# A change to a kernel

A Trainium2 kernel in raw Bass for eight cores. Each change is traced through the code before it is run; then its result is given, and at the end why.

## The inputs

From the reference program:

~~~python
kernel_name = 'mk_seq_postln_d1_jaxref_1024_51e3da'
def setup_inputs(seed: int = 0):
    np.random.seed(seed)
    _w = jnp.asarray
    def _L0_attn_setup():
        import jax, jax.numpy as jnp
        import numpy as np
        from jax import lax
        BATCH, LENGTH, D_MODEL = (2, 2048, 1024)
        D_STATE, D_CONV, D_INNER = (16, 4, 2048)
        key = jax.random.key(seed)
        ks = jax.random.split(key, 9)
        s = 0.02
        return {'x': jax.random.normal(ks[0], (BATCH, LENGTH, D_MODEL), jnp.float32), 'W_in': jax.random.normal(ks[1], (D_MODEL, 2 * D_INNER), jnp.float32) * s, 'conv_w': jax.random.normal(ks[2], (D_INNER, 1, D_CONV), jnp.float32) * s, 'conv_b': jax.random.normal(ks[3], (D_INNER,), jnp.float32) * s, 'W_xproj': jax.random.normal(ks[4], (D_INNER, 2 * D_STATE), jnp.float32) * s, 'W_dt': jax.random.normal(ks[5], (D_INNER, D_INNER), jnp.float32) * s, 'b_dt': jax.random.normal(ks[6], (D_INNER,), jnp.float32) * s, 'A_log': jnp.log(jnp.arange(1, D_STATE + 1, dtype=jnp.float32)), 'D_param': jnp.ones((D_INNER,), jnp.float32), 'W_out': jax.random.normal(ks[7], (D_INNER, D_MODEL), jnp.float32) * s}
    _L0_attn_in = _L0_attn_setup()
    def _L0_ffn_setup():
        import jax, jax.numpy as jnp
        import numpy as np
        TOP_K = 2
        key = jax.random.key(seed)
        ks = jax.random.split(key, 8)
        B, S, D = (2, 2048, 1024)
        N_r, N_s = (16, 2)
        u = jax.random.normal(ks[0], (B, S, D), dtype=jnp.float32)
        centroids = jax.random.normal(ks[1], (N_r, D), dtype=jnp.float32)
        expert_biases = jnp.zeros((N_r,), dtype=jnp.float32)
        Wr = jax.random.normal(ks[2], (N_r, D, D), dtype=jnp.float32) * (1.0 / np.sqrt(D))
        br = jax.random.normal(ks[3], (N_r, D), dtype=jnp.float32) * 0.01
        Ws = jax.random.normal(ks[4], (N_s, D, D), dtype=jnp.float32) * (1.0 / np.sqrt(D))
        bs = jax.random.normal(ks[5], (N_s, D), dtype=jnp.float32) * 0.01
        return {'u': u, 'centroids': centroids, 'expert_biases': expert_biases, 'Wr': Wr, 'br': br, 'Ws': Ws, 'bs': bs}
    _L0_ffn_in = _L0_ffn_setup()
    _d = {
        "L0_attn_x": _L0_attn_in["x"],
        "L0_attn_W_in": _L0_attn_in["W_in"],
        "L0_attn_conv_w": _L0_attn_in["conv_w"],
        "L0_attn_conv_b": _L0_attn_in["conv_b"],
        "L0_attn_W_xproj": _L0_attn_in["W_xproj"],
        "L0_attn_W_dt": _L0_attn_in["W_dt"],
        "L0_attn_b_dt": _L0_attn_in["b_dt"],
        "L0_attn_A_log": _L0_attn_in["A_log"],
        "L0_attn_D_param": _L0_attn_in["D_param"],
        "L0_attn_W_out": _L0_attn_in["W_out"],
        "L0_ffn_centroids": _L0_ffn_in["centroids"],
        "L0_ffn_expert_biases": _L0_ffn_in["expert_biases"],
        "L0_ffn_Wr": _L0_ffn_in["Wr"],
        "L0_ffn_br": _L0_ffn_in["br"],
        "L0_ffn_Ws": _L0_ffn_in["Ws"],
        "L0_ffn_bs": _L0_ffn_in["bs"],
    }
    _x0 = _d["L0_attn_x"]
    _d["L0_attn_x"] = jax.random.normal(jax.random.fold_in(jax.random.key(seed), 1), (4, 4096, 1024), dtype=_x0.dtype)
    del _x0
    return _d
~~~

## The kernel

This version passes the check below. Parts that the changes do not touch are left out, as marked.

~~~python
import contextlib
import numpy as np
import concourse.bass as bass
import concourse.mybir as mybir
from concourse.bass_utils import run_bass_kernel_spmd
F32 = mybir.dt.float32
BF16 = mybir.dt.bfloat16
I32 = mybir.dt.int32
ALU = mybir.AluOpType
AF = mybir.ActivationFunctionType
AX = mybir.AxisListType
D = 1024
C2 = 2048
NST = 16
TV = 4096
TA = 256
NCH = TV // TA
UW = 2 * TA
NU = 128
CT = C2 // 128
DT = D // 128
NEXP = 16
EPS = 1e-5
SPLIT = 11
NTX = 2 * SPLIT
NJX = 2 * NTX * 128 // 256
NBX = (2 * NTX * 128 + 16 * 255) // 256
NX = 3
NCV = 2
NDT = 2
RD = 10
RU = 12
RB = 4
RY = 6
RS = 3
RG = 3
LAG = 3
POOL_N = (2, 5, 8, 11, 14)
def tasks_at(nk, pk, k, u):
    out = []
    t = k + 1
    if t < nk:
        if u < 64 and u % 8 == 1:
            out.append(("xi", t, u // 8, 2))
        if u < 64 and u % 8 == 5:
            out.append(("cv", t, u // 8, 2))
        if u == 66:
            out.append(("bc", t, 0, 2))
        if k >= 0 and u >= 72 and (u - 72) % 7 == 0:
            out.append(("dt", t, (u - 72) // 7, 1))
    if k == 0 and u % 16 == 8 and u < 112:
        out.append(("dt", 0, u // 16 + 1, 2))
    if t < nk:
        if k >= 0 and u >= 69 and (u - 69) % 7 == 0 and u < 125:
            out.append(("dt", t, (u - 69) // 7, 0))
        if k < 0 and u == 69:
            out.append(("dt", t, 0, 2))
        if t >= pk and u == 124:
            out.append(("rs", t, 0, 2))
    if k >= pk and u in (10, 26, 42, 58, 74, 89, 109):
        out.append(("rs", k, (10, 26, 42, 58, 74, 89, 109).index(u) + 1, 2))
    return out
class Plan:
    def __init__(self, nk, pk):
        self.nk, self.pk = nk, pk
        self.use, self.step, self.slot = {}, {}, {}
        self.seq = {"x": [], "cv": [], "dt": []}
        self.at = []
        for g in range((nk + 1) * NU):
            ts = tasks_at(nk, pk, g // NU - 1, g % NU)
            self.at.append(ts)
            for kind, k, p, part in ts:
                key = (kind, k, p)
                if key not in self.use:
                    self.use[key] = len(self.use)
                    r = {"xi": "x", "rs": "x", "cv": "cv", "dt": "dt"}.get(kind)
                    if r:
                        self.slot[key] = len(self.seq[r])
                        self.seq[r].append(key)
                self.step[key] = g
        self.n = nk * NU
        self.r0 = pk * NU
        self.cd, self.cp = [], []
        d = q = 0
        for i in range(self.n):
            self.cd.append(d)
            self.cp.append(q)
            if i >= self.r0:
                if i % NST in POOL_N:
                    q += 1
                else:
                    d += 1
        self.nd, self.np = d, q
        self.hslot, self.hprev, held = [], [], {}
        for i in range(self.n):
            b = i % 5 if i < self.r0 else 3 + self.cp[i] % 2 if i % NST in POOL_N else self.cd[i] % 3
            self.hslot.append(b)
            self.hprev.append(held.get(b))
            held[b] = i
def build_nc():
# ... lines 101 to 103 left out
    dm = lambda n, s, t, k="ExternalInput": nc.dram_tensor(n, s, t, kind=k).ap()
# ... lines 105 to 136 left out
    PP = es.enter_context(nc.psum_tensor("PP", [128, 4096], F32))
    pb = [PP[:, i * 512:(i + 1) * 512] for i in range(8)]
    S = lambda n: es.enter_context(nc.semaphore(n))
# ... lines 140 to 160 left out
    s_mm = S("s_mm")
    s_ev = S("s_ev")
    s_halo = S("s_halo")
    s_u = S("s_u")
    s_xib = S("s_xib")
    s_e = S("s_e")
    s_d = S("s_d")
    s_sr = S("s_sr")
    s_dA = S("s_dA")
    s_keep = S("s_keep")
    s_ln = S("s_ln")
    s_first = S("s_first")
    s_fp = S("s_fp")
    s_put = S("s_put")
    s_b0 = [S(f"s_b0{i}") for i in range(2)]
    s_dbu = S("s_dbu")
    s_scan = S("s_scan")
    s_du = S("s_du")
# ... lines 179 to 229 left out
    def program(R, pl):
        esF = contextlib.ExitStack()
        NK, PK = pl.nk, pl.pk
        NN, R0 = pl.n, pl.r0
        USE, SLOT, STEP = pl.use, pl.slot, pl.step
        NPAIR = 8 * (NK - PK)
        NTT = 2 * (NK - PK)
        TCAP = NTT * 128
        NBLK = (2 * TCAP + 16 * 255) // 256
        NJ = 2 * TCAP // 256
        ids_hbm = ids_hbm_x[0:NEXP * TCAP // 2]
        sid128 = es.enter_context(nc.sbuf_tensor(f"sid128{R}", [128, 128], F32))
        sf = lambda n, s, t: esF.enter_context(nc.sbuf_tensor(n + R, s, t))
        colt = sf("colt", [128, 3 * CT + NST], F32)
        negA = sf("negA", [128, NST], F32)
# ... lines 245 to 251 left out
        xib = [sf(f"xib{i}", [128, CT * TA], BF16) for i in range(2)]
        u_b = [sf(f"u{i}", [128, UW], F32) for i in range(RU)]
        d_b = [sf(f"d{i}", [128, UW], F32) for i in range(RD)]
        du = [sf(f"du{i}", [128, UW], F32) for i in range(2)]
        dBu = [sf(f"dBu{i}", [128, UW], F32) for i in range(RB)]
        ym = [sf(f"ym{i}", [128, UW], F32) for i in range(RY)]
        hS = [sf(f"hS{i}", [128, UW], F32) for i in range(2)]
        sres = [sf(f"sres{i}", [128, UW], F32) for i in range(RS)]
        g_b = [sf(f"g{i}", [128, UW], BF16) for i in range(RG)]
        bcl = [sf(f"bcl{i}", [128, UW], F32) for i in range(NST)]
        b0 = [sf(f"b0{i}", [128, NST], F32) for i in range(2)]
        e0 = sf("e0", [128, RD * 2 * NST], F32)
        fpart = sf("fpart", [128, 4 * NST], F32)
        first = [sf(f"first{i}", [128, 2 * NST], F32) for i in range(2)]
        bcst = [sf(f"bcst{i}", [32, TA], F32) for i in range(2)]
        carry = sf("carry", [128, 2 * NU], F32)
# ... lines 268 to 272 left out
        half = lambda ap: ap.rearrange("p (c t) -> p c t", t=TA)
        rest = lambda ap: half(ap)[:, :, 1:TA]
        pairs = lambda ap: ap.rearrange("p (n c) -> p n c", c=2)
        decay = pb[0:2]
        hP = pb[2:5]
        yP = pb[5]
        dense = pb[6:8]
        def h_at(i):
            b = pl.hslot[i]
            return hP[b] if b < 3 else hS[b - 3][:]
        def ym_wait(e, i):
            if i % NST in POOL_N:
                e.wait_ge(s_ymp, pl.cp[i] + 1)
            else:
                e.wait_ge(s_ymd, pl.cd[i] + 1)
        def pool_front(ge):
            cast = lambda dst, src, sem: ge.dma_start(out=dst, in_=src).then_inc(sem, 16)
# ... lines 290 to 307 left out
            def make_dbu(i):
                q, n = i // NST, i % NST
                if n == 0:
                    ge.wait_ge(s_du, q + 1)
                ge.wait_ge(s_bc[n], 16 * (i // NU + 1))
                if i >= RB:
                    ge.wait_ge(s_scan, i - RB + 1)
                ge.tensor_tensor(rest(dBu[i % RB][:]), rest(du[q % 2][:]),
                                 bcl[n][:, 1:TA].rearrange("p (o t) -> p o t", o=1).broadcast_to([128, 2, TA - 1]),
                                 ALU.mult).then_inc(s_dbu, 1)
            def make_ym(i):
                ge.wait_ge(s_scan, i + 1)
                if i - R0 >= RY:
                    ge.wait_ge(s_ya, i - R0 - RY + 1)
                ge.tensor_tensor(half(ym[i % RY][:]), half(h_at(i)),
                                 bcl[i % NST][:, TA:].rearrange("p (o t) -> p o t", o=1).broadcast_to([128, 2, TA]),
                                 ALU.mult).then_inc(s_ymp, 1)
            make_dbu(0)
            make_dbu(1)
            for i in range(NN):
                if i + 2 < NN:
                    make_dbu(i + 2)
                j = i - 2
                if j >= R0 and j % NST in POOL_N:
                    make_ym(j)
# ... lines 333 to 343 left out
        def sp_front(sy):
            act = [[] for _ in range((NK + 1) * NU + NU)]
            sy.dma_start(out=sid128[:], in_=id128f).then_inc(s_const, 16)
            sy.dma_start(out=colt[:], in_=cols).then_inc(s_const, 16)
            def load_x(k):
# ... lines 349 to 370 left out
            def load_wcv(j):
                kind, k, p = pl.seq["cv"][j]
                if j >= NCV:
                    sy.wait_ge(s_mm, USE[pl.seq["cv"][j - NCV]] + 1)
                if k == 0:
                    sy.wait_ge(c_cv[p // 4], 16)
                sy.dma_start(out=wcv[j % NCV][:], in_=cv_bf[p]).then_inc(s_wcv[j % NCV], 16)
            def load_wdt(j):
                kind, k, p = pl.seq["dt"][j]
                if j >= NDT:
                    sy.wait_ge(s_mm, USE[pl.seq["dt"][j - NDT]] + 1)
                if k == 0:
                    sy.wait_ge(c_dt[p // 2], 16)
                sy.dma_start(out=wdt[j % NDT][:], in_=Wd_bf[p]).then_inc(s_wdt[j % NDT], 16)
            def store_bc(k):
                sy.wait_ge(s_ev, USE[("bc", k, 0)] + 1)
                sy.dma_start(out=bc_hbm[k], in_=bcst[k % 2][:]).then_inc(s_bcw, 16)
                sy.dma_start(out=b0_hbm[k:k + 1, :].rearrange("o n -> n o"),
                             in_=bcst[k % 2][0:NST, 0:1]).then_inc(s_bcw, 16)
            def load_b0(k):
                sy.wait_ge(s_bcw, 32 * (k + 1))
                if k >= 2:
                    sy.wait_ge(s_first, 8 * (k - 1))
                sy.dma_start(out=b0[k % 2][:],
                             in_=b0_hbm[k:k + 1, :].broadcast_to([128, NST])).then_inc(s_b0[k % 2], 16)
            def load_bc(k, n):
# ... lines 397 to 402 left out
                if k >= PK:
                    sy.dma_start(out=bcl[n][:].rearrange("p (j t) -> p j t", t=TA),
                                 in_=bc_hbm[k].rearrange("(j n) t -> n j t", n=NST)[n:n + 1]
                                 .broadcast_to([128, 2, TA])).then_inc(s_bc[n], 16)
                else:
                    sy.dma_start(out=bcl[n][:, 0:TA],
                                 in_=bc_hbm[k][n:n + 1, :].broadcast_to([128, TA])).then_inc(s_bc[n], 16)
            def store_g(r):
                k, p = PK + r // 8, r % 8
                sy.wait_ge(s_gate, r + 1)
                sy.dma_start(out=g_sp[k - PK][:, p * UW:(p + 1) * UW], in_=g_b[r % RG][:]).then_inc(s_gst[r % RG], 16)
            act[0].append((load_x, 0))
            for j in range(len(pl.seq["x"])):
# ... lines 416 to 419 left out
                act[50 if j < NDT else STEP[pl.seq["dt"][j - NDT]] + 1].append((load_wdt, j))
            act[64].append((load_x, 1))
            for k in range(NK):
                act[k * NU + 71].append((store_bc, k))
                act[k * NU + 73].append((load_b0, k))
                if k + 2 < NK:
                    act[(k + 1) * NU + 112].append((load_x, k + 2))
                for n in range(NST):
                    act[k * NU + (76 if k == 0 else 116 + n)].append((load_bc, k, n))
            for r in range(NPAIR):
                act[NU + R0 + NST * (r + 1) + 8].append((store_g, r))
            for todo in act:
                for f, *a in todo:
                    f(*a)
        def pe_front(te):
            def run(kind, k, p, part):
                key = (kind, k, p)
                t = USE[key]
                b = dense[t % 2]
                if part != 1 and t >= 2:
                    te.wait_ge(s_ev, t - 1)
                if kind in ("xi", "rs"):
                    j = SLOT[key]
# ... lines 443 to 468 left out
                if kind == "dt":
                    j = SLOT[key]
                    te.wait_ge(s_xib, 8 * (k + 1))
                    te.wait_ge(s_wdt[j % NDT], 16 * (j // NDT + 1))
                    for c in ((0, 1) if part == 2 else (part,)):
# ... lines 474 to 478 left out
                if part != 0:
                    mm.then_inc(s_mm, 1)
            def sum_y(i):
                q, n = i // NST, i % NST
                r = (i - R0) // NST
                ym_wait(te, i)
                if n == 0 and r >= 1:
                    te.wait_ge(s_gate, r)
                mm = te.matmul(yP, sid128[:], ym[i % RY][:], start=(n == 0), stop=(n == NST - 1))
                if n == 0:
                    te.wait_ge(s_u, q + 1)
                    for c in range(2):
                        ct = 2 * (q % 8) + c
                        mm = te.matmul(yP[:, c * TA:(c + 1) * TA], diagD[:, ct * 128:(ct + 1) * 128],
# ... lines 493 to 504 left out
        def act_front(se):
            se.wait_ge(s_const, 32)
            se.activation(out=negA[:], in_=Alog, func=AF.Exp).then_inc(s_expA, 1)
            se.wait_ge(s_negA, 1)
            se.wait_ge(s_init, 2)
            def evac(key):
                kind, k, p = key
                t = USE[key]
                b = dense[t % 2]
                q = 8 * k + p
                se.wait_ge(s_mm, t + 1)
                if kind == "xi":
                    if k >= 1:
                        se.wait_ge(s_mm, USE[("cv", k - 1, p)] + 1)
                        se.wait_ge(s_halo, k + 1)
                    se.activation(out=xr3[:, 2 * p:2 * p + 2, 3:3 + TA], in_=half(b),
                                  func=AF.Copy).then_inc(s_ev, 1)
                if kind == "cv":
                    if q >= RU:
                        se.wait_ge(s_du, q - RU + 1)
                        i = NST * (q - RU)
                        if i >= R0:
                            se.wait_ge(s_ya, i - R0 + 1)
                        se.wait_ge(s_xib, q - RU + 1)
                    for c in range(2):
                        ct = 2 * p + c
                        ins = se.activation(out=u_b[q % RU][:, c * TA:(c + 1) * TA],
                                            in_=b[:, c * TA:(c + 1) * TA],
                                            func=AF.Identity, bias=cvb_c[:, ct:ct + 1])
                    ins.then_inc(s_ev, 1)
                if kind == "bc":
                    if k >= 2:
                        se.wait_ge(s_bcw, 32 * (k - 1))
                    se.activation(out=bcst[k % 2][:], in_=b[0:32, 0:TA], func=AF.Copy).then_inc(s_ev, 1)
                    if k + 1 < NK:
                        se.wait_ge(s_mm, USE[("cv", k, 7)] + 1)
                        se.activation(out=xr3[:, :, 0:3], in_=xr3[:, :, TA:TA + 3],
                                      func=AF.Copy).then_inc(s_halo, 1)
                if kind == "dt":
                    if q >= RD:
                        se.wait_ge(s_du, q - RD + 1)
                        se.wait_ge(s_dA, NST * (q - RD + 1))
                    for c in range(2):
                        ct = 2 * p + c
                        ins = se.activation(out=d_b[q % RD][:, c * TA:(c + 1) * TA],
                                            in_=b[:, c * TA:(c + 1) * TA],
                                            func=AF.Exp, bias=bdt_c[:, ct:ct + 1])
                    ins.then_inc(s_ev, 1)
                    se.wait_ge(s_ev, t + 1)
                    se.activation(out=d_b[q % RD][:], in_=d_b[q % RD][:], func=AF.Ln,
                                  bias=1.0).then_inc(s_ln, 1)
                    se.wait_ge(s_ln, SLOT[key] + 1)
                    for c in range(2):
                        ins = se.activation(out=pairs(e0[:, (q % RD) * 32:(q % RD + 1) * 32])[:, :, c],
                                            in_=negA[:], func=AF.Exp,
                                            scale=d_b[q % RD][:, c * TA:c * TA + 1])
                    ins.then_inc(s_d, 1)
                if kind == "rs":
                    r = 8 * (k - PK) + p
                    if r >= RS:
                        se.wait_ge(s_gate, r - RS + 1)
                    se.activation(out=sres[r % RS][:], in_=b, func=AF.Copy).then_inc(s_ev, 1)
            def silu_u(q):
                se.wait_ge(s_ev, USE[("cv", q // 8, q % 8)] + 1)
                se.activation(out=u_b[q % RU][:], in_=u_b[q % RU][:], func=AF.Silu).then_inc(s_u, 1)
            def cast_u(q):
                k, p = q // 8, q % 8
                if k >= 2:
                    se.wait_ge(s_mm, USE[("dt", k - 2, 7)] + 1)
                se.wait_ge(s_u, q + 1)
                se.activation(out=xib[k % 2][:, p * UW:(p + 1) * UW], in_=u_b[q % RU][:],
                              func=AF.Copy).then_inc(s_xib, 1)
            def silu_res(r):
                se.wait_ge(s_ev, USE[("rs", PK + r // 8, r % 8)] + 1)
                se.activation(out=sres[r % RS][:], in_=sres[r % RS][:], func=AF.Silu).then_inc(s_sr, 1)
            def make_decay(i):
                q, n = i // NST, i % NST
                if n == 0:
                    se.wait_ge(s_d, SLOT[("dt", q // 8, q % 8)] + 1)
                if i >= 2:
                    se.wait_ge(s_scan, i - 1)
                se.activation(out=rest(decay[i % 2]), in_=rest(d_b[q % RD][:]), func=AF.Exp,
                              scale=negA[:, n:n + 1]).then_inc(s_dA, 1)
            def put_first(i):
                q, n = i // NST, i % NST
                if n == 0:
                    se.wait_ge(s_first, q + 1)
                if i >= RB:
                    se.wait_ge(s_scan, i - RB + 1)
                se.activation(out=half(dBu[i % RB][:])[:, :, 0:1],
                              in_=first[q % 2][:, 2 * n:2 * n + 2].rearrange("p (c o) -> p c o", o=1),
                              func=AF.Copy).then_inc(s_put, 1)
            def keep_carry(i):
                se.wait_ge(s_scan, i + 1)
                c = 2 * (i % NU)
                se.activation(out=carry[:, c:c + 2].rearrange("p (c o) -> p c o", o=1),
                              in_=half(h_at(i))[:, :, TA - 1:TA], func=AF.Copy).then_inc(s_keep, 1)
            for g in range((NK + 1) * NU):
                k, u = g // NU - 1, g % NU
                i = g - NU
                if i == 0:
                    make_decay(0)
                    put_first(0)
                    put_first(1)
                if i >= 0 and i + 1 < NN:
                    make_decay(i + 1)
                if i >= 0 and i + 2 < NN:
                    put_first(i + 2)
                if i >= 1:
                    keep_carry(i - 1)
                if g >= LAG:
                    for kind, tk, p, part in pl.at[g - LAG]:
                        if part != 0:
                            evac((kind, tk, p))
                if k + 1 < NK and u < 65 and u % 16 == 0 and u > 0:
                    q = 8 * (k + 1) + 2 * (u // 16 - 1)
                    silu_u(q)
                    silu_u(q + 1)
                if k >= PK and u % 16 == 0 and u > 0:
                    silu_res(8 * (k - PK) + u // 16)
                if k + 1 < NK and u < 65 and u % 16 == 0 and u > 0:
                    cast_u(q)
                    cast_u(q + 1)
                if k + 1 >= PK and k + 1 < NK and u == 127:
                    silu_res(8 * (k + 1 - PK))
            keep_carry(NN - 1)
        def dve_front(ve):
            ve.memset(xr3[:, :, 0:3], 0.0).then_inc(s_halo, 1)
            for b in range(2):
                ve.memset(half(decay[b])[:, :, 0:1], 0.0)
            ve.memset(carry[:], 0.0).then_inc(s_init, 1)
            ve.wait_ge(s_expA, 1)
            ve.tensor_scalar_mul(negA[:], negA[:], -1.0).then_inc(s_negA, 1)
            for ct in range(CT):
                dg = ve.tensor_scalar(diagD[:, ct * 128:(ct + 1) * 128], sid128[:], Dp_c[:, ct:ct + 1], None, ALU.mult)
            dg.then_inc(s_init, 1)
            ve.wait_ge(s_init, 2)
            def make_du(q):
                ve.wait_ge(s_u, q + 1)
                ve.wait_ge(s_d, SLOT[("dt", q // 8, q % 8)] + 1)
                if q >= 2:
                    ve.wait_ge(s_dbu, NST * (q - 1))
                ve.tensor_tensor(du[q % 2][:], d_b[q % RD][:], u_b[q % RU][:], ALU.mult).then_inc(s_du, 1)
            def make_first(q):
                k = q // 8
                ve.wait_ge(s_b0[k % 2], 16 * (k // 2 + 1))
                if q >= 8:
                    ve.wait_ge(s_keep, NST * (q - 7))
                if q >= 2:
                    ve.wait_ge(s_put, NST * (q - 1))
                ve.tensor_tensor(fpart[:, 0:32], e0[:, (q % RD) * 32:(q % RD + 1) * 32],
                                 carry[:, (q % 8) * 32:(q % 8 + 1) * 32], ALU.mult).then_inc(s_fp, 1)
                ve.wait_ge(s_du, q + 1)
                ve.tensor_tensor(pairs(fpart[:, 32:64]),
                                 b0[k % 2][:].rearrange("p (n o) -> p n o", o=1).broadcast_to([128, NST, 2]),
                                 half(du[q % 2][:])[:, :, 0].rearrange("p (o c) -> p o c", o=1).broadcast_to([128, NST, 2]),
                                 ALU.mult).then_inc(s_fp, 1)
                ve.wait_ge(s_fp, 2 * q + 2)
                ve.tensor_tensor(first[q % 2][:], fpart[:, 0:32], fpart[:, 32:64], ALU.add).then_inc(s_first, 1)
            def scan(i):
                ve.wait_ge(s_dbu, i + 1)
                ve.wait_ge(s_dA, i + 1)
                ve.wait_ge(s_put, i + 1)
                p = pl.hprev[i]
                if p is not None:
                    ve.wait_ge(s_keep, p + 1)
                    if p >= R0:
                        ym_wait(ve, p)
                ve.tensor_tensor_scan(out=h_at(i), data0=decay[i % 2], data1=dBu[i % RB][:], initial=0.0,
                                      op0=ALU.mult, op1=ALU.add).then_inc(s_scan, 1)
            def make_ym(i):
                ve.wait_ge(s_scan, i + 1)
                ve.wait_ge(s_keep, i + 1)
                ve.wait_ge(s_bc[i % NST], 16 * (i // NU + 1))
                if i - R0 >= RY:
                    ve.wait_ge(s_ya, i - R0 - RY + 1)
                ve.tensor_tensor(half(ym[i % RY][:]), half(h_at(i)),
                                 bcl[i % NST][:, TA:].rearrange("p (o t) -> p o t", o=1).broadcast_to([128, 2, TA]),
                                 ALU.mult).then_inc(s_ymd, 1)
            def gate(r):
                ve.wait_ge(s_ya, NST * (r + 1))
                ve.wait_ge(s_sr, r + 1)
                if r >= RG:
                    ve.wait_ge(s_gst[r % RG], 16 * (r // RG))
                ve.tensor_tensor(g_b[r % RG][:], yP, sres[r % RS][:], ALU.mult).then_inc(s_gate, 1)
            make_du(0)
            make_first(0)
            for i in range(NN):
                q, n = i // NST, i % NST
                scan(i)
                j = i - 2
                if j >= R0 and j % NST not in POOL_N:
                    make_ym(j)
                if n == 12 and i + 4 < NN:
                    make_du(q + 1)
                if n == 13 and i + 3 < NN:
                    make_first(q + 1)
                if n == 6 and i - NST >= R0:
                    gate((i - R0) // NST - 1)
            for j in range(NN - 2, NN):
                if j % NST not in POOL_N:
                    make_ym(j)
            gate(NPAIR - 1)
        def front_done(e):
            e.wait_ge(s_gate, NPAIR)
            for i in range(RG):
                e.wait_ge(s_gst[i], 16 * ((NPAIR - i + RG - 1) // RG))
            e.wait_ge(s_keep, NN)
            e.wait_ge(s_ya, NN - R0)
            e.wait_ge(s_mm, len(USE))
            e.wait_ge(s_ev, len(USE))
        esT = contextlib.ExitStack()
        esP = contextlib.ExitStack()
        esB = contextlib.ExitStack()
        tl = {}
        NSUB = 2 * NBLK
        def alloc_tail():
            st = lambda n, s, t: tl.setdefault(n, esT.enter_context(nc.sbuf_tensor(n + R, s, t)))
# ... lines 723 to 762 left out
            sp = lambda n, s, t: tl.setdefault(n, esP.enter_context(nc.sbuf_tensor(n + R, s, t)))
# ... lines 764 to 777 left out
        def alloc_blocks():
            sq = lambda n, s, t: tl.setdefault(n, esB.enter_context(nc.sbuf_tensor(n + R, s, t)))
            for i in range(3):
                sq(f"we{i}", [128, DT * D], BF16)
                sq(f"xg{i}", [128, 2 * D], BF16)
                sq(f"bT{i}", [128, D], BF16)
                sq(f"ys{i}", [128, 2 * D], F32)
            for i in range(4):
                sq(f"idt{i}", [128, 2], I32)
# ... lines 787 to 792 left out
            def load_g(c):
                if c >= 2:
                    sy.wait_ge(t_op, 2 * (c - 1))
                sy.dma_start(out=tl[f"gch{c % 2}"][:], in_=g_sp[c]).then_inc(t_g[c % 2], 16)
            def load_x1(i):
                if i >= 3:
                    sy.wait_ge(t_r, i - 2)
                sy.dma_start(out=tl[f"xt{i % 3}"][:],
                             in_=xtok[i * 128:(i + 1) * 128]).then_inc(t_x[i % 3], 16)
# ... lines 802 to 962 left out
            def sum_ws(q):
                ve.wait_ge(t_ws[q % 2], 32 * (q // 2 + 1))
                ve.tensor_tensor(tl["wsum"][:, q * D:(q + 1) * D], tl[f"wsa{q % 2}"], tl[f"wsb{q % 2}"],
                                 ALU.add).then_inc(t_wsum, 1)
# ... lines 967 to 1196 left out
            def ids(b):
                if b >= 4:
                    ge.wait_ge(t_xg[(b - 4) % 3], 32 * ((b - 4) // 3 + 1))
                ge.indirect_dma_start(
                    out=tl[f"idt{b % 4}"][:], out_offset=None, in_=ids_hbm,
                    in_offset=bass.IndirectOffsetOnAxis(ap=tl["idix"][:, b:b + 1], axis=0),
                ).then_inc(t_id[b % 4], 16)
# ... lines 1204 to 1235 left out
        PAIR = (0, 2, 6)
# ... lines 1237 to 1379 left out
    first = Plan(SPLIT, 0)
    second = Plan(NCH, SPLIT)
    blk = es.enter_context(nc.Block())
    def emit(_):
        role = nc.values_load(role_t[0:1, 0:1], min_val=0, max_val=1,
                              skip_runtime_bounds_check_because="the launch passes 0 or 1")
        with nc.If(role == 0):
            program("a", first)
        with nc.Else():
            program("b", second)
# ... lines 1390 to 1392 left out
def kernel(L0_attn_x, L0_attn_W_in, L0_attn_conv_w, L0_attn_conv_b,
# ... lines 1394 to 1397 left out
    B = x.shape[0]
# ... lines 1399 to 1428 left out
    for c in range(8):
# ... lines 1430 to 1432 left out
        tcon = np.tile(row, (128, 1))
# ... lines 1434 to 1453 left out
~~~

## The check

Each version is built for the chip and then run in the instruction-level simulator with its race detector on. The run must end, and the outputs must be finite and agree with the reference within bounds. A version can fail by a data race, a semaphore race, a deadlock, NaN or inf, wrong values, a read of memory that it has not written, or a refusal by the build. The simulator fills memory that was never written with NaN and refuses most reads of bytes that still belong to an earlier tile.

## Change 1, to the kernel above

~~~diff
--- before.py
+++ after.py
@@ -30,12 +30,15 @@
 NDT = 2
 RD = 10
 RU = 12
-RB = 4
+RB = 8
 RY = 6
 RS = 3
 RG = 3
 LAG = 3
 POOL_N = (2, 5, 8, 11, 14)
+RSG = 3
+AHEAD = 4
+CLAMP = 40.0
 def tasks_at(nk, pk, k, u):
     out = []
     t = k + 1
@@ -44,27 +47,28 @@
             out.append(("xi", t, u // 8, 2))
         if u < 64 and u % 8 == 5:
             out.append(("cv", t, u // 8, 2))
-        if u == 66:
+        if u == 73:
             out.append(("bc", t, 0, 2))
-        if k >= 0 and u >= 72 and (u - 72) % 7 == 0:
-            out.append(("dt", t, (u - 72) // 7, 1))
-    if k == 0 and u % 16 == 8 and u < 112:
-        out.append(("dt", 0, u // 16 + 1, 2))
+        if k >= 0 and u >= 78 and (u - 78) % 6 == 0 and u < 126:
+            out.append(("dt", t, (u - 78) // 6, 1))
+    if k == 0 and u in (2, 18, 34, 50, 66, 80, 98):
+        out.append(("dt", 0, u // 16 + 1 if u != 80 else 6, 2))
     if t < nk:
-        if k >= 0 and u >= 69 and (u - 69) % 7 == 0 and u < 125:
-            out.append(("dt", t, (u - 69) // 7, 0))
-        if k < 0 and u == 69:
+        if k >= 0 and u >= 75 and (u - 75) % 6 == 0 and u < 123:
+            out.append(("dt", t, (u - 75) // 6, 0))
+        if k < 0 and u == 76:
             out.append(("dt", t, 0, 2))
         if t >= pk and u == 124:
             out.append(("rs", t, 0, 2))
-    if k >= pk and u in (10, 26, 42, 58, 74, 89, 109):
-        out.append(("rs", k, (10, 26, 42, 58, 74, 89, 109).index(u) + 1, 2))
+    if k >= pk and u in (10, 26, 42, 58, 74, 91, 109):
+        out.append(("rs", k, (10, 26, 42, 58, 74, 91, 109).index(u) + 1, 2))
     return out
 class Plan:
     def __init__(self, nk, pk):
         self.nk, self.pk = nk, pk
         self.use, self.step, self.slot = {}, {}, {}
         self.seq = {"x": [], "cv": [], "dt": []}
+        self.sig = {}
         self.at = []
         for g in range((nk + 1) * NU):
             ts = tasks_at(nk, pk, g // NU - 1, g % NU)
@@ -78,6 +82,8 @@
                         self.slot[key] = len(self.seq[r])
                         self.seq[r].append(key)
                 self.step[key] = g
+                if part and kind in ("cv", "rs"):
+                    self.sig[key] = len(self.sig)
         self.n = nk * NU
         self.r0 = pk * NU
         self.cd, self.cp = [], []
@@ -92,8 +98,8 @@
                     d += 1
         self.nd, self.np = d, q
         self.hslot, self.hprev, held = [], [], {}
-        for i in range(self.n):
-            b = i % 5 if i < self.r0 else 3 + self.cp[i] % 2 if i % NST in POOL_N else self.cd[i] % 3
+        for i in range(self.r0, self.n):
+            b = 3 + self.cp[i] % 2 if i % NST in POOL_N else self.cd[i] % 3
             self.hslot.append(b)
             self.hprev.append(held.get(b))
             held[b] = i
@@ -161,11 +167,13 @@
     s_mm = S("s_mm")
     s_ev = S("s_ev")
     s_halo = S("s_halo")
-    s_u = S("s_u")
     s_xib = S("s_xib")
-    s_e = S("s_e")
+    s_re = S("s_re")
+    s_ex = S("s_ex")
+    s_lg = S("s_lg")
+    s_sg = S("s_sg")
+    s_mul = S("s_mul")
     s_d = S("s_d")
-    s_sr = S("s_sr")
     s_dA = S("s_dA")
     s_keep = S("s_keep")
     s_ln = S("s_ln")
@@ -253,8 +261,12 @@
         u_b = [sf(f"u{i}", [128, UW], F32) for i in range(RU)]
         d_b = [sf(f"d{i}", [128, UW], F32) for i in range(RD)]
         du = [sf(f"du{i}", [128, UW], F32) for i in range(2)]
-        dBu = [sf(f"dBu{i}", [128, UW], F32) for i in range(RB)]
-        ym = [sf(f"ym{i}", [128, UW], F32) for i in range(RY)]
+        dBuA = sf("dBu", [128, RB * UW], F32)
+        dBu = [dBuA[:, i * UW:(i + 1) * UW] for i in range(RB)]
+        ymA = sf("ym", [128, RY * UW], F32)
+        ym = [ymA[:, i * UW:(i + 1) * UW] for i in range(RY)]
+        sg = [sf(f"sg{i}", [128, UW], F32) for i in range(RSG)]
+        kcol = sf("kcol", [128, 1], F32)
         hS = [sf(f"hS{i}", [128, UW], F32) for i in range(2)]
         sres = [sf(f"sres{i}", [128, UW], F32) for i in range(RS)]
         g_b = [sf(f"g{i}", [128, UW], BF16) for i in range(RG)]
@@ -278,7 +290,9 @@
         yP = pb[5]
         dense = pb[6:8]
         def h_at(i):
-            b = pl.hslot[i]
+            if i < R0:
+                return ym[i % RY]
+            b = pl.hslot[i - R0]
             return hP[b] if b < 3 else hS[b - 3][:]
         def ym_wait(e, i):
             if i % NST in POOL_N:
@@ -312,21 +326,45 @@
                 ge.wait_ge(s_bc[n], 16 * (i // NU + 1))
                 if i >= RB:
                     ge.wait_ge(s_scan, i - RB + 1)
-                ge.tensor_tensor(rest(dBu[i % RB][:]), rest(du[q % 2][:]),
+                ge.tensor_tensor(rest(dBu[i % RB]), rest(du[q % 2][:]),
                                  bcl[n][:, 1:TA].rearrange("p (o t) -> p o t", o=1).broadcast_to([128, 2, TA - 1]),
                                  ALU.mult).then_inc(s_dbu, 1)
             def make_ym(i):
                 ge.wait_ge(s_scan, i + 1)
                 if i - R0 >= RY:
                     ge.wait_ge(s_ya, i - R0 - RY + 1)
-                ge.tensor_tensor(half(ym[i % RY][:]), half(h_at(i)),
+                elif R0:
+                    ge.wait_ge(s_keep, R0)
+                ge.tensor_tensor(half(ym[i % RY]), half(h_at(i)),
                                  bcl[i % NST][:, TA:].rearrange("p (o t) -> p o t", o=1).broadcast_to([128, 2, TA]),
                                  ALU.mult).then_inc(s_ymp, 1)
-            make_dbu(0)
-            make_dbu(1)
+            def make_first(q):
+                k = q // 8
+                ge.wait_ge(s_b0[k % 2], 16 * (k // 2 + 1))
+                ge.wait_ge(s_d, SLOT[("dt", k, q % 8)] + 1)
+                if q >= 8:
+                    ge.wait_ge(s_keep, NST * (q - 7))
+                if q >= 1:
+                    ge.wait_ge(s_first, q)
+                ge.tensor_tensor(fpart[:, 0:32], e0[:, (q % RD) * 32:(q % RD + 1) * 32],
+                                 carry[:, (q % 8) * 32:(q % 8 + 1) * 32], ALU.mult).then_inc(s_fp, 1)
+                ge.wait_ge(s_du, q + 1)
+                ge.tensor_tensor(pairs(fpart[:, 32:64]),
+                                 b0[k % 2][:].rearrange("p (n o) -> p n o", o=1).broadcast_to([128, NST, 2]),
+                                 half(du[q % 2][:])[:, :, 0].rearrange("p (o c) -> p o c", o=1).broadcast_to([128, NST, 2]),
+                                 ALU.mult).then_inc(s_fp, 1)
+                ge.wait_ge(s_fp, 2 * q + 2)
+                if q >= 2:
+                    ge.wait_ge(s_put, 4 * (q - 1))
+                ge.tensor_tensor(first[q % 2][:], fpart[:, 0:32], fpart[:, 32:64], ALU.add).then_inc(s_first, 1)
+            make_first(0)
+            for i in range(AHEAD):
+                make_dbu(i)
             for i in range(NN):
-                if i + 2 < NN:
-                    make_dbu(i + 2)
+                if i + AHEAD < NN:
+                    make_dbu(i + AHEAD)
+                if i % NST == 10 and i + NST < NN:
+                    make_first(i // NST + 1)
                 j = i - 2
                 if j >= R0 and j % NST in POOL_N:
                     make_ym(j)
@@ -420,12 +458,12 @@
                 act[50 if j < NDT else STEP[pl.seq["dt"][j - NDT]] + 1].append((load_wdt, j))
             act[64].append((load_x, 1))
             for k in range(NK):
-                act[k * NU + 71].append((store_bc, k))
-                act[k * NU + 73].append((load_b0, k))
+                act[k * NU + 78].append((store_bc, k))
+                act[k * NU + 80].append((load_b0, k))
                 if k + 2 < NK:
                     act[(k + 1) * NU + 112].append((load_x, k + 2))
                 for n in range(NST):
-                    act[k * NU + (76 if k == 0 else 116 + n)].append((load_bc, k, n))
+                    act[k * NU + (83 if k == 0 else 116 + n)].append((load_bc, k, n))
             for r in range(NPAIR):
                 act[NU + R0 + NST * (r + 1) + 8].append((store_g, r))
             for todo in act:
@@ -484,9 +522,9 @@
                 ym_wait(te, i)
                 if n == 0 and r >= 1:
                     te.wait_ge(s_gate, r)
-                mm = te.matmul(yP, sid128[:], ym[i % RY][:], start=(n == 0), stop=(n == NST - 1))
+                mm = te.matmul(yP, sid128[:], ym[i % RY], start=(n == 0), stop=(n == NST - 1))
                 if n == 0:
-                    te.wait_ge(s_u, q + 1)
+                    te.wait_ge(s_mul, pl.sig[("cv", q // 8, q % 8)] + 1)
                     for c in range(2):
                         ct = 2 * (q % 8) + c
                         mm = te.matmul(yP[:, c * TA:(c + 1) * TA], diagD[:, ct * 128:(ct + 1) * 128],
@@ -550,33 +588,49 @@
                                             in_=b[:, c * TA:(c + 1) * TA],
                                             func=AF.Exp, bias=bdt_c[:, ct:ct + 1])
                     ins.then_inc(s_ev, 1)
-                    se.wait_ge(s_ev, t + 1)
-                    se.activation(out=d_b[q % RD][:], in_=d_b[q % RD][:], func=AF.Ln,
-                                  bias=1.0).then_inc(s_ln, 1)
-                    se.wait_ge(s_ln, SLOT[key] + 1)
-                    for c in range(2):
-                        ins = se.activation(out=pairs(e0[:, (q % RD) * 32:(q % RD + 1) * 32])[:, :, c],
-                                            in_=negA[:], func=AF.Exp,
-                                            scale=d_b[q % RD][:, c * TA:c * TA + 1])
-                    ins.then_inc(s_d, 1)
                 if kind == "rs":
                     r = 8 * (k - PK) + p
                     if r >= RS:
                         se.wait_ge(s_gate, r - RS + 1)
                     se.activation(out=sres[r % RS][:], in_=b, func=AF.Copy).then_inc(s_ev, 1)
-            def silu_u(q):
-                se.wait_ge(s_ev, USE[("cv", q // 8, q % 8)] + 1)
-                se.activation(out=u_b[q % RU][:], in_=u_b[q % RU][:], func=AF.Silu).then_inc(s_u, 1)
-            def cast_u(q):
-                k, p = q // 8, q % 8
-                if k >= 2:
-                    se.wait_ge(s_mm, USE[("dt", k - 2, 7)] + 1)
-                se.wait_ge(s_u, q + 1)
-                se.activation(out=xib[k % 2][:, p * UW:(p + 1) * UW], in_=u_b[q % RU][:],
-                              func=AF.Copy).then_inc(s_xib, 1)
-            def silu_res(r):
-                se.wait_ge(s_ev, USE[("rs", PK + r // 8, r % 8)] + 1)
-                se.activation(out=sres[r % RS][:], in_=sres[r % RS][:], func=AF.Silu).then_inc(s_sr, 1)
+            def log_delta(key):
+                q = 8 * key[1] + key[2]
+                se.wait_ge(s_ev, USE[key] + 1)
+                se.activation(out=d_b[q % RD][:], in_=d_b[q % RD][:], func=AF.Ln, bias=1.0).then_inc(s_ln, 1)
+            def first_decay(key):
+                q = 8 * key[1] + key[2]
+                se.wait_ge(s_ln, SLOT[key] + 1)
+                if q >= RD:
+                    se.wait_ge(s_first, q - RD + 1)
+                for c in range(2):
+                    ins = se.activation(out=pairs(e0[:, (q % RD) * 32:(q % RD + 1) * 32])[:, :, c],
+                                        in_=negA[:], func=AF.Exp,
+                                        scale=d_b[q % RD][:, c * TA:c * TA + 1])
+                ins.then_inc(s_d, 1)
+            def sig_in(key):
+                kind, k, p = key
+                if kind == "cv":
+                    return u_b[(8 * k + p) % RU][:]
+                return sres[(8 * (k - PK) + p) % RS][:]
+            def sig_clamp(key):
+                j = pl.sig[key]
+                se.wait_ge(s_ev, USE[key] + 1)
+                if j >= RSG:
+                    se.wait_ge(s_mul, j - RSG + 1)
+                se.activation(out=sg[j % RSG][:], in_=sig_in(key), func=AF.Relu, bias=kcol[:]).then_inc(s_re, 1)
+            def sig_exp(key):
+                j = pl.sig[key]
+                se.wait_ge(s_re, j + 1)
+                se.activation(out=sg[j % RSG][:], in_=sg[j % RSG][:], func=AF.Exp, scale=-1.0,
+                              bias=kcol[:]).then_inc(s_ex, 1)
+            def sig_log(key):
+                j = pl.sig[key]
+                se.wait_ge(s_ex, j + 1)
+                se.activation(out=sg[j % RSG][:], in_=sg[j % RSG][:], func=AF.Ln, bias=1.0).then_inc(s_lg, 1)
+            def sig_out(key):
+                j = pl.sig[key]
+                se.wait_ge(s_lg, j + 1)
+                se.activation(out=sg[j % RSG][:], in_=sg[j % RSG][:], func=AF.Exp, scale=-1.0).then_inc(s_sg, 1)
             def make_decay(i):
                 q, n = i // NST, i % NST
                 if n == 0:
@@ -585,53 +639,70 @@
                     se.wait_ge(s_scan, i - 1)
                 se.activation(out=rest(decay[i % 2]), in_=rest(d_b[q % RD][:]), func=AF.Exp,
                               scale=negA[:, n:n + 1]).then_inc(s_dA, 1)
-            def put_first(i):
-                q, n = i // NST, i % NST
-                if n == 0:
-                    se.wait_ge(s_first, q + 1)
-                if i >= RB:
-                    se.wait_ge(s_scan, i - RB + 1)
-                se.activation(out=half(dBu[i % RB][:])[:, :, 0:1],
-                              in_=first[q % 2][:, 2 * n:2 * n + 2].rearrange("p (c o) -> p c o", o=1),
+            def put_first(g):
+                q = g // 4
+                se.wait_ge(s_first, q + 1)
+                if g >= 2:
+                    se.wait_ge(s_scan, 4 * g - 4)
+                c = 8 * (g % 4)
+                se.activation(out=dBuA[:, 4 * (g % 2) * UW:4 * (g % 2 + 1) * UW].rearrange("p (a c t) -> p a c t", c=2, t=TA)[:, :, :, 0],
+                              in_=first[q % 2][:, c:c + 8].rearrange("p (a c) -> p a c", c=2),
                               func=AF.Copy).then_inc(s_put, 1)
+            def keep_two(i):
+                se.wait_ge(s_scan, i + 2)
+                c = 2 * (i % NU)
+                w = i % RY
+                se.activation(out=carry[:, c:c + 4].rearrange("p (a c) -> p a c", c=2),
+                              in_=ymA[:, w * UW:(w + 2) * UW].rearrange("p (a c t) -> p a c t", c=2, t=TA)[:, :, :, TA - 1],
+                              func=AF.Copy).then_inc(s_keep, 2)
             def keep_carry(i):
                 se.wait_ge(s_scan, i + 1)
                 c = 2 * (i % NU)
                 se.activation(out=carry[:, c:c + 2].rearrange("p (c o) -> p c o", o=1),
                               in_=half(h_at(i))[:, :, TA - 1:TA], func=AF.Copy).then_inc(s_keep, 1)
             for g in range((NK + 1) * NU):
-                k, u = g // NU - 1, g % NU
                 i = g - NU
                 if i == 0:
                     make_decay(0)
                     put_first(0)
-                    put_first(1)
                 if i >= 0 and i + 1 < NN:
                     make_decay(i + 1)
-                if i >= 0 and i + 2 < NN:
-                    put_first(i + 2)
-                if i >= 1:
+                if i >= 0 and i % 4 == 2 and i + 2 < NN:
+                    put_first(i // 4 + 1)
+                if i > R0:
                     keep_carry(i - 1)
+                elif i > 0 and i % 2 == 0:
+                    keep_two(i - 2)
                 if g >= LAG:
                     for kind, tk, p, part in pl.at[g - LAG]:
-                        if part != 0:
+                        if part:
                             evac((kind, tk, p))
-                if k + 1 < NK and u < 65 and u % 16 == 0 and u > 0:
-                    q = 8 * (k + 1) + 2 * (u // 16 - 1)
-                    silu_u(q)
-                    silu_u(q + 1)
-                if k >= PK and u % 16 == 0 and u > 0:
-                    silu_res(8 * (k - PK) + u // 16)
-                if k + 1 < NK and u < 65 and u % 16 == 0 and u > 0:
-                    cast_u(q)
-                    cast_u(q + 1)
-                if k + 1 >= PK and k + 1 < NK and u == 127:
-                    silu_res(8 * (k + 1 - PK))
+                if g >= LAG + 1:
+                    for kind, tk, p, part in pl.at[g - LAG - 1]:
+                        if part and kind == "dt":
+                            log_delta((kind, tk, p))
+                        if kind in ("cv", "rs"):
+                            sig_clamp((kind, tk, p))
+                if g >= LAG + 2:
+                    for kind, tk, p, part in pl.at[g - LAG - 2]:
+                        if part and kind == "dt":
+                            first_decay((kind, tk, p))
+                        if kind in ("cv", "rs"):
+                            sig_exp((kind, tk, p))
+                if g >= LAG + 3:
+                    for kind, tk, p, part in pl.at[g - LAG - 3]:
+                        if kind in ("cv", "rs"):
+                            sig_log((kind, tk, p))
+                if g >= LAG + 4:
+                    for kind, tk, p, part in pl.at[g - LAG - 4]:
+                        if kind in ("cv", "rs"):
+                            sig_out((kind, tk, p))
             keep_carry(NN - 1)
         def dve_front(ve):
             ve.memset(xr3[:, :, 0:3], 0.0).then_inc(s_halo, 1)
             for b in range(2):
                 ve.memset(half(decay[b])[:, :, 0:1], 0.0)
+            ve.memset(kcol[:], CLAMP)
             ve.memset(carry[:], 0.0).then_inc(s_init, 1)
             ve.wait_ge(s_expA, 1)
             ve.tensor_scalar_mul(negA[:], negA[:], -1.0).then_inc(s_negA, 1)
@@ -640,37 +711,39 @@
             dg.then_inc(s_init, 1)
             ve.wait_ge(s_init, 2)
             def make_du(q):
-                ve.wait_ge(s_u, q + 1)
-                ve.wait_ge(s_d, SLOT[("dt", q // 8, q % 8)] + 1)
+                ve.wait_ge(s_mul, pl.sig[("cv", q // 8, q % 8)] + 1)
+                ve.wait_ge(s_ln, SLOT[("dt", q // 8, q % 8)] + 1)
                 if q >= 2:
                     ve.wait_ge(s_dbu, NST * (q - 1))
+                    ve.wait_ge(s_first, q - 1)
                 ve.tensor_tensor(du[q % 2][:], d_b[q % RD][:], u_b[q % RU][:], ALU.mult).then_inc(s_du, 1)
-            def make_first(q):
-                k = q // 8
-                ve.wait_ge(s_b0[k % 2], 16 * (k // 2 + 1))
-                if q >= 8:
-                    ve.wait_ge(s_keep, NST * (q - 7))
-                if q >= 2:
-                    ve.wait_ge(s_put, NST * (q - 1))
-                ve.tensor_tensor(fpart[:, 0:32], e0[:, (q % RD) * 32:(q % RD + 1) * 32],
-                                 carry[:, (q % 8) * 32:(q % 8 + 1) * 32], ALU.mult).then_inc(s_fp, 1)
-                ve.wait_ge(s_du, q + 1)
-                ve.tensor_tensor(pairs(fpart[:, 32:64]),
-                                 b0[k % 2][:].rearrange("p (n o) -> p n o", o=1).broadcast_to([128, NST, 2]),
-                                 half(du[q % 2][:])[:, :, 0].rearrange("p (o c) -> p o c", o=1).broadcast_to([128, NST, 2]),
-                                 ALU.mult).then_inc(s_fp, 1)
-                ve.wait_ge(s_fp, 2 * q + 2)
-                ve.tensor_tensor(first[q % 2][:], fpart[:, 0:32], fpart[:, 32:64], ALU.add).then_inc(s_first, 1)
+            def mul_sig(key):
+                kind, k, p = key
+                j = pl.sig[key]
+                ve.wait_ge(s_sg, j + 1)
+                if kind == "cv":
+                    q = 8 * k + p
+                    ve.tensor_tensor(u_b[q % RU][:], u_b[q % RU][:], sg[j % RSG][:], ALU.mult).then_inc(s_mul, 1)
+                else:
+                    r = 8 * (k - PK) + p
+                    ve.tensor_tensor(sres[r % RS][:], sres[r % RS][:], sg[j % RSG][:], ALU.mult).then_inc(s_mul, 1)
+            def cast_u(key):
+                kind, k, p = key
+                if k >= 2:
+                    ve.wait_ge(s_mm, USE[("dt", k - 2, 7)] + 1)
+                ve.wait_ge(s_mul, pl.sig[key] + 1)
+                ve.tensor_copy(xib[k % 2][:, p * UW:(p + 1) * UW], u_b[(8 * k + p) % RU][:]).then_inc(s_xib, 1)
             def scan(i):
                 ve.wait_ge(s_dbu, i + 1)
                 ve.wait_ge(s_dA, i + 1)
-                ve.wait_ge(s_put, i + 1)
-                p = pl.hprev[i]
+                ve.wait_ge(s_put, i // 4 + 1)
+                if RY <= i < R0:
+                    ve.wait_ge(s_keep, i - RY + 1)
+                p = pl.hprev[i - R0] if i >= R0 else None
                 if p is not None:
                     ve.wait_ge(s_keep, p + 1)
-                    if p >= R0:
-                        ym_wait(ve, p)
-                ve.tensor_tensor_scan(out=h_at(i), data0=decay[i % 2], data1=dBu[i % RB][:], initial=0.0,
+                    ym_wait(ve, p)
+                ve.tensor_tensor_scan(out=h_at(i), data0=decay[i % 2], data1=dBu[i % RB], initial=0.0,
                                       op0=ALU.mult, op1=ALU.add).then_inc(s_scan, 1)
             def make_ym(i):
                 ve.wait_ge(s_scan, i + 1)
@@ -678,29 +751,39 @@
                 ve.wait_ge(s_bc[i % NST], 16 * (i // NU + 1))
                 if i - R0 >= RY:
                     ve.wait_ge(s_ya, i - R0 - RY + 1)
-                ve.tensor_tensor(half(ym[i % RY][:]), half(h_at(i)),
+                elif R0:
+                    ve.wait_ge(s_keep, R0)
+                ve.tensor_tensor(half(ym[i % RY]), half(h_at(i)),
                                  bcl[i % NST][:, TA:].rearrange("p (o t) -> p o t", o=1).broadcast_to([128, 2, TA]),
                                  ALU.mult).then_inc(s_ymd, 1)
             def gate(r):
                 ve.wait_ge(s_ya, NST * (r + 1))
-                ve.wait_ge(s_sr, r + 1)
+                ve.wait_ge(s_mul, pl.sig[("rs", PK + r // 8, r % 8)] + 1)
                 if r >= RG:
                     ve.wait_ge(s_gst[r % RG], 16 * (r // RG))
                 ve.tensor_tensor(g_b[r % RG][:], yP, sres[r % RS][:], ALU.mult).then_inc(s_gate, 1)
-            make_du(0)
-            make_first(0)
-            for i in range(NN):
+            for g in range((NK + 1) * NU):
+                i = g - NU
                 q, n = i // NST, i % NST
-                scan(i)
+                if i == 0:
+                    make_du(0)
+                if i >= 0:
+                    scan(i)
                 j = i - 2
                 if j >= R0 and j % NST not in POOL_N:
                     make_ym(j)
-                if n == 12 and i + 4 < NN:
+                if i >= 0 and n == 7 and i + NST < NN:
                     make_du(q + 1)
-                if n == 13 and i + 3 < NN:
-                    make_first(q + 1)
                 if n == 6 and i - NST >= R0:
                     gate((i - R0) // NST - 1)
+                if g >= LAG + 6:
+                    for kind, tk, p, part in pl.at[g - LAG - 6]:
+                        if kind in ("cv", "rs"):
+                            mul_sig((kind, tk, p))
+                if g >= LAG + 7:
+                    for kind, tk, p, part in pl.at[g - LAG - 7]:
+                        if kind == "cv":
+                            cast_u((kind, tk, p))
             for j in range(NN - 2, NN):
                 if j % NST not in POOL_N:
                     make_ym(j)
~~~

### Trace

1. Hunks in order.
 - Constants: `RB` 4 to 8; `RSG`, `AHEAD`, `CLAMP` new.
 - `tasks_at`: bc to u=73, dt parts to 75+6p and 78+6p, first-block dt to (2,18,34,50,66,80,98), one rs from 89 to 91. `Plan.sig` numbers cv and rs tasks; `hslot`/`hprev` start at R0.
 - Semaphores: `s_u`, `s_e`, `s_sr` go; `s_re`, `s_ex`, `s_lg`, `s_sg`, `s_mul` come.
 - `dBuA`, `ymA` become single tensors; `sg`, `kcol` are new; `h_at(i<R0)` is a ym slot.
 - Pool takes `make_first` and runs four dBu ahead. SP slots for bc/b0 move. PE waits on `s_mul`.
 - ACT: silu becomes Relu, Exp, Ln, Exp; dt evacuation is split over three steps; `put_first` covers four rows, `keep_two` two.
 - DVE: `mul_sig`, `cast_u`, new waits, loop over g.

2. Does the new sigmoid compute silu? `Relu(x+40)` gives r; `Exp(-r+40)` gives exp(-x), capped at exp(40), about 2.4e17; `Ln(1+e)`; `Exp(-l)` is 1/(1+exp(-x)). `mul_sig` multiplies by x. All finite; the rounding of x+40 is near 2e-6. `kcol` is memset on DVE before `carry`'s memset, whose `then_inc(s_init, 1)` ACT awaits through `s_init` 2; DVE is a strict FIFO queue. Values are right.

3. Do the dt parts share a dense bank with another task between them? Part 0 at 75,81,...,117, part 1 at 78,84,...,120: eight each. The rs at 74, 91, 109, 124 and dt(0,·) at 80, 98 fall in gaps (90–93, 108–111, 78–81, 96–99). So USE order equals completion order, and `s_ev`/`s_mm` counts stay exact. First-block mapping: 2→1, 18→2, 34→3, 50→4, 66→5, 80→6, 98→7. All present.

4. dBu ring. `put_first(g)` writes slots 4(g%2) to 4(g%2)+3 and waits `s_scan` 4g-4, the end of group g-2. For g=2 that is 4. It is issued at i=4g-2, after which ACT needs nothing later from DVE. `make_dbu(i)` waits `s_scan` i-7. `scan(i)` waits `s_put` i//4+1. Output and input views are both [128,4,2]; column 0 is disjoint from `rest`. Closed.

5. `make_first(q)` on Pool: operands e0, carry, fpart, b0, du are all SBUF, legal for GPSIMD, and elementwise on each core's own partitions. Who protects each buffer?
 - carry: read after `s_keep` 16(q-7); overwritten by keeps only after scans that need `put`, thus `s_first` q+1.
 - fpart: `s_first` q before the next write.
 - first: `s_put` 4(q-1), exactly the groups of q-2.
 - du: `make_du(q)` waits `s_first` q-1 besides `s_dbu`.
 - e0: `first_decay` waits `s_first` q-RD+1.
 - b0: `load_b0` waits `s_first` 8(k-1).

6. Does Pool's earlier position deadlock? `make_first(1)` at i=10 needs `s_du` 2 from DVE step 7 and `s_d` from ACT step 7 (task u=2, +5). dBu up to 14 is already issued. DVE step 7 needs `s_ln` from ACT step 6. For p=7: u=98, Ln at 102, `make_du(7)` at 103, `first_decay` at 103, `make_first(7)` at 106. p=6: 84 against 87, 85 against 90. No cycle.
 Start: `make_first(0)` waits du(0) at DVE i=0, whose Ln was at ACT g=80; ACT's `put_first(0)` follows. Closed.

7. h in ym for i<R0 (second role, R0=1408). `scan(i)` waits `s_keep` i-5. For i=6 that is 1; `keep_two(0)`, at ACT i=2 after `s_scan` 2, raises it to 2. `w=i%RY` is 0, 2 or 4, so `(w+2)*UW` stays within 6*UW. At i=R0 the `elif` runs `keep_two(R0-2)`; from R0+1 `keep_carry(i-1)` starts at R0. The total is NN. For R0=0, `i > R0` takes the single form throughout. The first six `make_ym` wait `s_keep` R0 before overwriting h. The Trainium skill speaks of compute semaphores incrementing by 1 where `s_keep` takes 2; whether an increment of 2 is refused is not settled by it, a residual risk.

8. sg ring of three. Keys come at 5, 10, 13, 21, 26, 29...: clamp at +4, mul at +9. Clamp of 21 at step 25 waits the mul of 5, at step 14. `s_mul` chains through ACT's reads, so the in-place product cannot overtake the Relu read. sres: p=7 at 109, mul 118, gate at 134; p=0 at 124, mul at next-block 5, gate at 22. u_b reuse still waits `s_du`, `s_ya` and `s_xib`, now raised by DVE after the mul.

9. Does PE block? bc at u=73 needs `s_xib` for eight casts; the last cv is 61, its cast at DVE step 71, and that needs ACT only to step 68. (The exact bc waits and the `sum_y` lag are left out.) PE's n==0 wait on the previous gate clears at DVE local step 6 of the unit. That step needs only the decay and keep at the head of ACT step 5, ahead of its evacuation of a task in class 2 mod 16 such as u=18. `mul_sig` at or before that step concerns tasks at least eight steps older. No cycle in the printed lines.

10. PSUM banks. `keep_carry` reads hP on ACT and `make_ym` on DVE waits `s_keep` i+1; reuse waits keep and `ym_wait`. The Trainium skill's PSUM page treats overlapping reads by two engines in one bank and quadrant as a collision, and `s_keep` separates them. Decay banks keep `s_scan` i-1 and `s_dA`. For i<R0 no hP bank is used.

11. SP. store_bc at 78 follows the bc evacuation at 76; load_b0 at 80; first load_bc at 83. Next-block bcl slots at 116+n; Pool wants n=0 at its step 124. store_g at slot 120 waits the gate of DVE step 118. `load_bc`'s own waits are partly left out.

12. Space. dBu grows 8 KiB and sg adds 6 KiB, 14 KiB in all. The printed front tensors come to nearly 150 KiB per partition; the weight, xr and diagD allocations are left out, so no total can be formed. Some risk remains here.

13. Drain. The last rs at u=109 reaches `mul_sig` at 118, inside the loop. `front_done` waits gate, keep, ya, mm and ev; every new instruction feeds one of these. `s_u` and `s_sr` have no printed reader left.

14. No fault was found. The riskiest new access is the scan into ym slots read by `keep_two`, closed by `ve.wait_ge(s_keep, i - RY + 1)` and by the `s_keep` R0 wait at the handover. The remaining doubts are the unseen space total and the increment of 2. The forecast is a pass.

Verdict before the run: it passes the check (chance of passing: 77 in 100).

### Result

The version passed the check. It also gave the right result on a Trainium2 chip.

## Why change 1 passed

A near version deadlocked:

~~~text
DeadlockException: Deadlock detected!
simulate(): machine quiescent with 5 timeline(s) still parked — deadlock:
  Core 0: ACT waits for DVE, DVE waits for ACT.
  The program has branches, so an instruction said to be still to come may never run.
  Core 0: ACT is stuck at I-19489 (EventSemaphore, just before kernel.py:640): s_scan (Sem169) is 8 and must be >= 9. DVE I-29862 (TensorScalarPtr, kernel.py:746) would add 1, but comes 7 instructions after I-29855, where DVE is stuck; 3447 more instructions would add to it.
[cut]
~~~

From that version to this one:

~~~diff
--- before.py
+++ after.py
@@ -48,19 +48,19 @@
         if u < 64 and u % 8 == 5:
             out.append(("cv", t, u // 8, 2))
-        if u == 66:
+        if u == 73:
             out.append(("bc", t, 0, 2))
-        if k >= 0 and u >= 72 and (u - 72) % 7 == 0:
-            out.append(("dt", t, (u - 72) // 7, 1))
-    if k == 0 and u % 16 == 8 and u < 112:
-        out.append(("dt", 0, u // 16 + 1, 2))
+        if k >= 0 and u >= 78 and (u - 78) % 6 == 0 and u < 126:
+            out.append(("dt", t, (u - 78) // 6, 1))
+    if k == 0 and u in (2, 18, 34, 50, 66, 80, 98):
+        out.append(("dt", 0, u // 16 + 1 if u != 80 else 6, 2))
     if t < nk:
-        if k >= 0 and u >= 69 and (u - 69) % 7 == 0 and u < 125:
-            out.append(("dt", t, (u - 69) // 7, 0))
-        if k < 0 and u == 69:
+        if k >= 0 and u >= 75 and (u - 75) % 6 == 0 and u < 123:
+            out.append(("dt", t, (u - 75) // 6, 0))
+        if k < 0 and u == 76:
             out.append(("dt", t, 0, 2))
         if t >= pk and u == 124:
             out.append(("rs", t, 0, 2))
-    if k >= pk and u in (10, 26, 42, 58, 74, 89, 109):
-        out.append(("rs", k, (10, 26, 42, 58, 74, 89, 109).index(u) + 1, 2))
+    if k >= pk and u in (10, 26, 42, 58, 74, 91, 109):
+        out.append(("rs", k, (10, 26, 42, 58, 74, 91, 109).index(u) + 1, 2))
     return out
 class Plan:
@@ -459,10 +459,10 @@
             act[64].append((load_x, 1))
             for k in range(NK):
-                act[k * NU + 71].append((store_bc, k))
-                act[k * NU + 73].append((load_b0, k))
+                act[k * NU + 78].append((store_bc, k))
+                act[k * NU + 80].append((load_b0, k))
                 if k + 2 < NK:
                     act[(k + 1) * NU + 112].append((load_x, k + 2))
                 for n in range(NST):
-                    act[k * NU + (76 if k == 0 else 116 + n)].append((load_bc, k, n))
+                    act[k * NU + (83 if k == 0 else 116 + n)].append((load_bc, k, n))
             for r in range(NPAIR):
                 act[NU + R0 + NST * (r + 1) + 8].append((store_g, r))
~~~

The easiest place to break was the new early `make_du(q + 1)` at `n == 7`, which waits on `s_ln` for the next unit's delta. In the first block the line `if k == 0 and u in (2, 18, 34, 50, 66, 80, 98)` keeps it right. dt(0,1) at u=2 gets its `log_delta` at ACT step 2+LAG+1 = 6, before DVE step 7 needs it.

The near version put dt(0,1) at u=8, so its Ln came at ACT step 12. ACT cannot reach step 12: in step 9 `make_decay(10)` waits `s_scan` 9, which is scan(8). DVE issues scan(8) only after `make_du(1)`. That is the message's "s_scan (Sem169) is 8 and must be >= 9".

DVE's instruction is likely the `s_ln` wait. With R0=0, the product, the dBu, dA, put, keep and ym waits, then scan(8), make exactly the "7 instructions" from I-29855 to I-29862. The rule comes from the code: each engine's program is one ordered stream.

The bc task at u=66 looks like a second cycle in later blocks. Its evacuation at ACT step 69 needs the cast at DVE step 71, behind scan(71), whose decay is issued at ACT step 70 (not run). The move to u=73 puts the evacuation at 76.

The trace in hindsight. The forecast was right. Step 6 decided it: "DVE step 7 needs `s_ln` from ACT step 6", with 102 against 103 and 84 against 87 for the later units; these recount correctly. Step 9 closed the bc risk with one wrong number: "that needs ACT only to step 68". DVE step 71 begins with scan(71), whose decay is issued at ACT step 70; 70 is still before the evacuation at 76. Step 4 is false in "after which ACT needs nothing later from DVE": in step i=6 `keep_carry(5)` follows `put_first(2)` and waits `s_scan` 6, above the 4 of the put. The result settles the doubts about space and the `s_keep` increment of 2. Steps 9, 11 and 12 partly rested on left-out lines.

To carry over. When a software-pipelined kernel moves a consumer earlier on one engine or adds stages before a result, recount for every task, the first block's separate schedule included, the step at which each engine produces it against the step that waits, including the waits at the head of those steps.
